# A change to a kernel

A Trainium2 kernel in Tile for eight cores. Each change is traced through the code before it is run; then its result is given, and at the end why.

## The reference

~~~python
import numpy as np
import jax
import jax.numpy as jnp
def _softmax(x, axis=-1):
    return jax.nn.softmax(x, axis=axis)
def _gelu(x):
    return jax.nn.gelu(x, approximate=True)
def _silu(x):
    return jax.nn.silu(x)
def _sigmoid(x):
    return jax.nn.sigmoid(x)
def _layernorm(x, axis=-1, eps=1e-05):
    m = jnp.mean(x, axis=axis, keepdims=True)
    v = jnp.var(x, axis=axis, keepdims=True)
    return (x - m) / jnp.sqrt(v + eps)
def _scatter_add(tgt, idx, src, axis=0):
    return tgt.at[idx].add(src)
def _segment_sum(src, seg, n):
    return jax.ops.segment_sum(src, seg, n)
kernel_name = 'mk_recurrent_d1_jaxref_r4_f7f2bd'
def setup_float32(seed: int=0):
    np.random.seed(seed)
    _w = jnp.asarray
    def _L0_attn_setup():
        import jax, jax.numpy as jnp
        import numpy as np
        B, S, HMODEL = (2, 1024, 512)
        NH, HD, K = (16, 128, 4)
        RMS_EPS = 1e-05
        L2_EPS = 1e-06
        def causal_conv_silu(x, w):
            Kw = w.shape[1]
            xp = jnp.pad(x, ((0, 0), (Kw - 1, 0), (0, 0)))
            out = sum((w[:, i] * xp[:, i:i + x.shape[1], :] for i in range(Kw)))
            return jax.nn.silu(out)
        def l2norm(x):
            return x * jax.lax.rsqrt(jnp.sum(x * x, axis=-1, keepdims=True) + L2_EPS)
        key = jax.random.key(0)
        ks = jax.random.split(key, 10)
        def p(k, shape, std=0.02):
            return jax.random.normal(k, shape, jnp.float32) * std
        return {'x': jax.random.normal(ks[0], (B, S, HMODEL), jnp.float32), 'Wq': p(ks[1], (NH * HD, HMODEL)), 'Wk': p(ks[2], (NH * HD, HMODEL)), 'Wv': p(ks[3], (NH * HD, HMODEL)), 'Wb': p(ks[4], (NH, HMODEL)), 'Wo': p(ks[5], (HMODEL, NH * HD)), 'conv_q': p(ks[6], (NH * HD, K), 0.3), 'conv_k': p(ks[7], (NH * HD, K), 0.3), 'conv_v': p(ks[8], (NH * HD, K), 0.3), 'rms_w': jnp.ones((HD,), jnp.float32)}
    _L0_attn_in = _L0_attn_setup()
    def _L0_ffn_setup():
        import jax, jax.numpy as jnp
        import numpy as np
        DIM_IN = 512
        DIM_HIDDEN = 2048
        key = jax.random.key(0)
        k_x, k_g, k_u, k_d = jax.random.split(key, 4)
        s_in = 1.0 / np.sqrt(DIM_IN)
        s_hid = 1.0 / np.sqrt(DIM_HIDDEN)
        x = jax.random.normal(k_x, (4, 512, DIM_IN), dtype=jnp.float32)
        w_gate = jax.random.uniform(k_g, (DIM_HIDDEN, DIM_IN), jnp.float32, -s_in, s_in)
        w_up = jax.random.uniform(k_u, (DIM_HIDDEN, DIM_IN), jnp.float32, -s_in, s_in)
        w_down = jax.random.uniform(k_d, (DIM_IN, DIM_HIDDEN), jnp.float32, -s_hid, s_hid)
        return {'x': x, 'w_gate': w_gate, 'w_up': w_up, 'w_down': w_down}
    _L0_ffn_in = _L0_ffn_setup()
    _d = {'L0_attn_x': _L0_attn_in['x'], 'L0_attn_Wq': _L0_attn_in['Wq'], 'L0_attn_Wk': _L0_attn_in['Wk'], 'L0_attn_Wv': _L0_attn_in['Wv'], 'L0_attn_Wb': _L0_attn_in['Wb'], 'L0_attn_Wo': _L0_attn_in['Wo'], 'L0_attn_conv_q': _L0_attn_in['conv_q'], 'L0_attn_conv_k': _L0_attn_in['conv_k'], 'L0_attn_conv_v': _L0_attn_in['conv_v'], 'L0_attn_rms_w': _L0_attn_in['rms_w'], 'L0_ffn_w_gate': _L0_ffn_in['w_gate'], 'L0_ffn_w_up': _L0_ffn_in['w_up'], 'L0_ffn_w_down': _L0_ffn_in['w_down']}
    _x0 = _d['L0_attn_x']
    _d['L0_attn_x'] = jax.random.normal(jax.random.fold_in(jax.random.key(0), 1), (2, 1024, 512), dtype=_x0.dtype)
    del _x0
    return _d
def reference_float32(L0_attn_x, L0_attn_Wq, L0_attn_Wk, L0_attn_Wv, L0_attn_Wb, L0_attn_Wo, L0_attn_conv_q, L0_attn_conv_k, L0_attn_conv_v, L0_attn_rms_w, L0_ffn_w_gate, L0_ffn_w_up, L0_ffn_w_down):
    def _L0_attn_ref(x, Wq, Wk, Wv, Wb, Wo, conv_q, conv_k, conv_v, rms_w):
        import jax, jax.numpy as jnp
        import numpy as np
        B, S, HMODEL = (2, 1024, 512)
        NH, HD, K = (16, 128, 4)
        RMS_EPS = 1e-05
        L2_EPS = 1e-06
        def causal_conv_silu(x, w):
            Kw = w.shape[1]
            xp = jnp.pad(x, ((0, 0), (Kw - 1, 0), (0, 0)))
            out = sum((w[:, i] * xp[:, i:i + x.shape[1], :] for i in range(Kw)))
            return jax.nn.silu(out)
        def l2norm(x):
            return x * jax.lax.rsqrt(jnp.sum(x * x, axis=-1, keepdims=True) + L2_EPS)
        b, s, _ = x.shape
        nh = Wb.shape[0]
        hd = Wq.shape[0] // nh
        q = causal_conv_silu(x @ Wq.T, conv_q)
        k = causal_conv_silu(x @ Wk.T, conv_k)
        v = causal_conv_silu(x @ Wv.T, conv_v)
        q = q.reshape(b, s, nh, hd)
        k = k.reshape(b, s, nh, hd)
        v = v.reshape(b, s, nh, hd)
        beta = jax.nn.sigmoid(x @ Wb.T)
        q = l2norm(q) * hd ** (-0.5)
        k = l2norm(k)
        qT = jnp.moveaxis(q, 1, 0)
        kT = jnp.moveaxis(k, 1, 0)
        vT = jnp.moveaxis(v, 1, 0)
        bT = jnp.moveaxis(beta, 1, 0)
        def step(state, inp):
            qt, kt, vt, bt = inp
            pred = jnp.einsum('bhd,bhdv->bhv', kt, state)
            delta = bt[..., None] * (vt - pred)
            state = state + jnp.einsum('bhd,bhv->bhdv', kt, delta)
            ot = jnp.einsum('bhd,bhdv->bhv', qt, state)
            return (state, ot)
        s0 = jnp.zeros((b, nh, hd, hd), x.dtype)
        _, o = jax.lax.scan(step, s0, (qT, kT, vT, bT))
        o = jnp.moveaxis(o, 0, 1)
        o = o * jax.lax.rsqrt(jnp.mean(o * o, axis=-1, keepdims=True) + RMS_EPS) * rms_w
        o = o.reshape(b, s, nh * hd) @ Wo.T
        return o
    def _L0_ffn_ref(x, w_gate, w_up, w_down):
        import jax, jax.numpy as jnp
        import numpy as np
        DIM_IN = 512
        DIM_HIDDEN = 2048
        gate = jnp.einsum('bsd,hd->bsh', x, w_gate)
        up = jnp.einsum('bsd,hd->bsh', x, w_up)
        gated = jax.nn.silu(gate) * up
        return jnp.einsum('bsh,dh->bsd', gated, w_down)
    x = L0_attn_x
    xn = _layernorm(x, axis=-1)
    s = _L0_attn_ref(xn, L0_attn_Wq, L0_attn_Wk, L0_attn_Wv, L0_attn_Wb, L0_attn_Wo, L0_attn_conv_q, L0_attn_conv_k, L0_attn_conv_v, L0_attn_rms_w)
    g = _silu(_L0_ffn_ref(xn, L0_ffn_w_gate, L0_ffn_w_up, L0_ffn_w_down))
    x = x + s * g
    return x
_drawn_inputs = setup_float32
def setup_float32(seed=0):
    import zlib
    import numpy as np
    out = dict(_drawn_inputs(seed))
    spreads = {'L0_attn_rms_w': (1.0, 0.6)}
    factors = {'L0_attn_Wb': 4.337}
    for name, (base, spread) in spreads.items():
        noise = np.random.default_rng([zlib.crc32(name.encode()), seed]).standard_normal(out[name].shape)
        drawn = base * np.exp(spread * noise) if base else spread * noise
        out[name] = jnp.asarray(drawn.astype(out[name].dtype))
    for name, factor in factors.items():
        out[name] = (out[name] * factor).astype(out[name].dtype)
    return out
def setup_inputs():
    return {k: jnp.asarray(v).astype(jnp.bfloat16) for k, v in setup_float32(0).items()}
def reference(**inputs):
    out = reference_float32(**{k: v.astype(jnp.float32) for k, v in inputs.items()})
    return jax.tree.map(lambda v: v.astype(jnp.bfloat16), out)
~~~

## The kernel

This version passes the check below. Parts that the changes do not touch are left out, as marked.

~~~python
import numpy as np
import ml_dtypes
import concourse.tile as tile
import concourse.bass as bass
from concourse import mybir
from contextlib import ExitStack
BF = mybir.dt.bfloat16
F32 = mybir.dt.float32
A = mybir.ActivationFunctionType
OP = mybir.AluOpType
PSUM = bass.MemoryType.PSUM
DRAM = bass.MemoryType.DRAM
NH = 4
HALF = 512
GROUPS = [list(range(8))]
COLS = [[(0, 512)], [(0, 256), (256, 512)]]
def input_shard_spec():
    hs = ("core_b", "hbm")
    return {
        "L0_attn_Wq": (hs, None),
        "L0_attn_Wk": (hs, None),
        "L0_attn_Wv": (hs, None),
        "L0_attn_Wb": (hs, None),
        "L0_attn_conv_q": (hs, None),
        "L0_attn_conv_k": (hs, None),
        "L0_attn_conv_v": (hs, None),
    }
def _constants():
    p = np.arange(128)
    ident = np.eye(128, dtype=np.float32)
    id32 = (p[:, None] % 32 == np.arange(32)[None, :]).astype(np.float32)
    s, t = p[:, None], p[None, :]
    up = -(s < t).astype(np.float32)
    mt = (s <= t).astype(np.float32)
    gsel = (p[:, None] // 32 == np.arange(4)[None, :]).astype(np.float32)
    tt, ss = p[:, None] % 32, np.arange(32)[None, :]
    mk = [((((tt ^ ss) >> l) == 1) & (tt > ss)).astype(np.float32) for l in range(5)]
    bd = (p[:, None] // 32 == p[None, :] // 32).astype(np.float32)
    return np.concatenate([ident, id32, up, mt, gsel] + mk + [bd], axis=1).astype(ml_dtypes.bfloat16)
class Buf:
    def __init__(self, pool):
        self.pool, self.users, self.slot = pool, [], None
class Task:
    def __init__(self, opts, fn, deps, bufs, lat, n):
        self.n = 2 * n
        self.opts, self.fn, self.deps, self.bufs, self.lat = opts, fn, deps, bufs, lat
        self.succ, self.prio, self.start, self.end, self.eng = [], 0.0, None, None, None
class Plan:
    def __init__(self, pools, ready):
        self.tasks, self.pools, self.free = [], {k: [0.0] * n for k, n in pools.items()}, dict(ready)
        self.words, self.block = 70, 0.0
        self.bank = {}
    def add(self, opts, fn, deps=(), bufs=(), lat=0.0, n=4, bias=0.0):
        t = Task(opts, fn, [d for d in deps if d is not None], list(bufs), lat, n)
        t.bias = bias
        for d in t.deps:
            d.succ.append(t)
        for b in t.bufs:
            b.users.append(t)
        self.tasks.append(t)
        return t
    BLOCK, REFILL = 256, 3.65
    def fetch(self, t, now):
        if "T" not in t.opts:
            return 0.0, self.block
        room = self.BLOCK - self.words % self.BLOCK
        if t.n < room:
            return 0.0, self.block
        cross = now + t.opts["T"] * room / t.n
        begin = max(cross, self.block + self.REFILL)
        return begin - cross, begin
    GAP = {"T": 0.2, "A": 0.16, "V": 0.15, "P": 0.08, "D": 0.16, "X": 0.0}
    BANKS = ("ps", "sp")
    @staticmethod
    def edge(d, e):
        if d.eng == e and e == "T":
            return 0.0
        if d.lat:
            return d.lat
        return 0.2 if d.eng == "T" else 0.08 if d.eng == "P" else 0.16
    def solve(self):
# ... lines 82 to 87 left out
        while nleft:
            started, nxt = False, []
            avail.sort(key=lambda t: -t.prio)
            for e in self.free:
# ... lines 92 to 97 left out
                for t in cands:
# ... lines 99 to 142 left out
                    nleft -= 1
                    started = True
                    break
            if not started:
                nxt = [x for x in nxt if x > now + eps]
                assert nxt, ("plan is stuck", [(t.fn.__name__, sorted(t.opts), [b.pool for b in t.bufs if b.slot is None]) for t in avail],
                             {k: v for k, v in self.pools.items()})
                now = min(nxt)
        return order
def kernel(tc, ins, outs):
    E = mybir.EngineType
    with tc.manual_schedule(engines={E.PE, E.Activation, E.DVE, E.Pool, E.SP}):
        _body(tc, ins, outs)
def _body(tc, ins, outs):
    nc = tc.nc
    out = outs[0]
    V, S, G, PE = nc.vector, nc.scalar, nc.gpsimd, nc.tensor
    cb_np = _constants()
    cb_d = nc.inline_tensor(cb_np, name="cbt")
    with ExitStack() as ctx:
        P = ctx.enter_context(tc.tile_pool(name="persist", bufs=1))
        PD = ctx.enter_context(tc.tile_pool(name="bounce", bufs=1, space=DRAM))
        PP = ctx.enter_context(tc.tile_pool(name="banks", bufs=1, space=PSUM))
# ... lines 166 to 168 left out
        cb = P.tile([128, 708], BF, name="cb")
# ... lines 170 to 173 left out
        wT = P.tile([128, 3, 4, 512], BF, name="wT")
        WI = {"k": 0, "v": 1, "q": 2}
        AQ = P.tile([128, 32, 128], BF, name="AQ")
        xs = [AQ[:, 16 * h:16 * h + 16, :].rearrange("p (a b) c -> p a (b c)", a=4) for h in range(2)]
        cw = P.tile([128, 3, 4, 4], BF, name="cw")
        KTa = P.tile([128, 5, NH, 128], BF, name="KTa")
        wb = KTa[0:4, 0].rearrange("p a b -> p (a b)")
        rmsw_b = P.tile([128, 1], BF, name="rmsw_b")
        xo = P.tile([128, 2, 512], BF, name="xo")
        zc = P.tile([128, 6], BF, name="zc")
        V.memset(zc[:], 0.0)
        scr = [PD.tile([128, 2, 1027], BF, name=f"scr{j}") for j in range(4)]
        def load_x(h, t, n):
            nc.sync.dma_start(out=xs[h][:, t:t + n],
                              in_=xf[bass.ds(boff + h * HALF + t * 128, n * 128), :].rearrange("(t p) d -> p t d", p=128))
# ... lines 189 to 204 left out
        wgT = P.tile([128, 4, 2048], BF, name="wgT")
        wuT = P.tile([128, 4, 2048], BF, name="wuT")
        wdT = P.tile([128, 16, 512], BF, name="wdT")
        woT = P.tile([128, 16, 512], BF, name="woT")
        ones = P.tile([128, 1], BF, name="ones")
        zeros = P.tile([128, 128], BF, name="zeros")
        G_half = P.tile([128, 16], F32, name="phalf")
        mhalf = P.tile([128, 4], F32, name="mhalf")
        V.memset(ones[:], 1.0)
        V.memset(zeros[:], 0.0)
        G.memset(mhalf[:], -0.5)
        G.memset(G_half[:], 0.5)
        warm = P.tile([128, 1], BF, name="warm")
        S.activation(out=warm[:], in_=ones[:], func=A.Silu)
        xnT = P.tile([128, 4, 1024], BF, name="xnT")
        hT = xnT[:].rearrange("p a (b c) -> p (a b) c", c=256)
        xoT = P.tile([128, 4, 256], BF, name="xoT")
        snd0 = wT[:, 0].rearrange("p a (b c) -> p (a b c)", c=64).rearrange("p (s h t) -> p s h t", s=8, h=4)
        rcv0 = wT[:, 1].rearrange("p a (b c) -> p (a b c)", c=64).rearrange("p (s h t) -> p s h t", s=8, h=4)
        gt = wT[:, 2, 0:2]
        ym = [wT[:, 2, 2], wT[:, 2, 3]]
        QT = P.tile([128, NH, 1024], BF, name="QT")
        Kh = P.tile([128, 8, NH, 128], BF, name="Kh")
        Vh = P.tile([128, 8, NH, 128], BF, name="Vh")
        epq = P.tile([128, 8, NH], F32, name="epq")
        sb = P.tile([128, 8, NH], F32, name="sb")
        be = P.tile([128, 8, NH], F32, name="be")
        th = P.tile([128, 8, NH], F32, name="th")
        ssk = P.tile([128, 8, NH], F32, name="ssk")
        se = P.tile([128, 8, NH], F32, name="se")
        rk = P.tile([128, 8, NH], F32, name="rk")
        sk = P.tile([128, 8, NH], F32, name="sk")
        so = P.tile([128, 8, NH], F32, name="so")
        s2 = P.tile([128, 8, NH], F32, name="s2")
        ro = P.tile([128, 8, NH], F32, name="ro")
        halo = P.tile([128, 4, 3], BF, name="halo")
        Wd = P.tile([128, NH, 4, 128], BF, name="Wd")
        Wst = P.tile([128, 32, 32], BF, name="Wst")
        KT = [KTa[:, c] for c in range(5)] + [Wd[:, c] for c in range(3)]
        wbT = P.tile([128, 4, 4], BF, name="wbT")
        rmsw = P.tile([128, 1], F32, name="rmsw")
        cwf = P.tile([128, 4, 4], F32, name="cwf")
        cwm = P.tile([128, 4, 8, 4], BF, name="cwm")
        cst = P.tile([128, 32], BF, name="cst")
        jk = P.tile([128, 128], BF, name="jk")
        jv = P.tile([128, 128], BF, name="jv")
        mv = P.tile([128, 10, 2], F32, name="mv")
        lst = P.tile([128, 10, 6], F32, name="lst")
        lve = P.tile([128, 10], F32, name="lve")
        lrs = P.tile([128, 10], F32, name="lrs")
        shapes = {
            "pre": ([128, 4, 515], 2), "stk": ([128, 2, 4, HALF], 3), "kv": ([128, 4, 128], 3), "AD": ([128, 8, 128], 2),
            "xn": ([128, 512], 3), "AK": ([128, 8, 128], 2), "Tt": ([128, 8, 128], 3),
            "TL": ([128, 8, 64], 2), "Yc": ([128, 8, 32], 3), "Tc": ([128, 8, 32], 4),
            "TTc": ([128, 8, 32], 4), "R": ([128, NH, 128], 2), "U": ([128, NH, 128], 3), "Sn": ([128, NH, 128], 4),
            "On": ([128, NH, 128], 2),
        }
        slots = {k: [P.tile(sh, BF, name=f"{k}_{i}") for i in range(n)] for k, (sh, n) in shapes.items()}
        slots["ps"] = [PP.tile([128, 512], F32, name=f"bank{i}") for i in range(7)]
        Sp = PP.tile([128, NH, 128], F32, name="Sp")
        plan = Plan({k: len(v) for k, v in slots.items()}, {"T": 0.6, "A": 3.0, "V": 0.6, "P": 0.6, "D": 16.0, "X": 0.0})
        add = plan.add
        def B(b):
            return slots[b.pool][b.slot]
        def F(b, *shape):
            v = B(b)[:]
            return v if not shape else v.rearrange("p (a b) -> p a b", a=shape[0])
        def H(b, n):
            return B(b)[:].bitcast(BF)[:, 0:512].rearrange("p (a b) -> p a b", a=n)
        def copy(e, dst, src, scale=None):
            if e == "A":
                S.activation(out=dst, in_=src, func=A.Copy, scale=1.0 if scale is None else scale)
            elif scale is None:
                (V if e == "V" else G).tensor_copy(out=dst, in_=src)
            else:
                V.tensor_scalar(out=dst, in0=src, scalar1=scale, scalar2=None, op0=OP.mult)
        EV = {"A": 0.5, "V": 0.62}
        EH = {"A": 0.29, "V": 0.35}
        EB = {"V": 0.35, "A": 0.5}
        def at(t):
            k = add({"X": 0.0}, lambda e: None, lat=t)
            return k
        def load(o, i):
            return add({"D": 2.12}, lambda e: nc.sync.dma_start_transpose(out=o, in_=i), lat=2.0)
        zer = []
        for k, eng in (("Tt", {"P": 0.9, "V": 0.6}), ("TL", {"P": 0.4})):
            zer.append([add(eng, lambda e, s=s: (V if e == "V" else G).memset(s[:], 0.0)) for s in slots[k]])
        cbl, cwl, wbl = at(3.5), at(4.5), at(5.0)
        def f_wb(b):
            for kc in range(4):
                PE.transpose(B(b)[:].bitcast(BF)[:, kc * 4:kc * 4 + 4], wb[:, kc * 128:(kc + 1) * 128], cb[0:4, 0:4])
        b = Buf("ps")
        t = add({"T": 0.4}, lambda e, b=b: f_wb(b), [wbl, cbl], [b])
        wbT_t = add({"V": 0.1}, lambda e, b=b: V.tensor_copy(out=wbT[:].rearrange("p a b -> p (a b)"), in_=B(b)[:].bitcast(BF)[:, 0:16]), [t], [b])
        rmsw_t = add({"V": 0.1}, lambda e: V.tensor_copy(out=rmsw[:], in_=rmsw_b[:]), [at(8.0)])
        t = add({"V": 0.1}, lambda e: V.tensor_copy(out=cwf[:], in_=cw[:, 1]), [cwl])
        Wd_t = []
        for h in range(NH):
            def f_wd(e, h=h):
                for k in range(4):
                    (V if e == "V" else G).tensor_scalar(out=Wd[:, h, k, :], in0=ident, scalar1=cwf[:, h, k:k + 1], scalar2=None, op0=OP.mult)
            Wd_t.append(add({"V": 0.66, "P": 2.3}, f_wd, [t, cbl]))
        def f_cwm(e):
            for k in range(4):
                for jj, j in enumerate((0, 2)):
                    (V if e == "V" else G).tensor_tensor(out=cwm[:, k, 4 * jj:4 * jj + 4], in0=cw[:, j, :, k].unsqueeze(2).to_broadcast([128, 4, 4]),
                                    in1=gsel.unsqueeze(1).to_broadcast([128, 4, 4]), op=OP.mult)
        t = add({"V": 0.7, "P": 2.2}, f_cwm, [cwl, cbl])
        b = Buf("ps")
        def f_pc(b):
            for k in range(4):
                PE.matmul(B(b)[32 * k:32 * k + 32, 0:32], lhsT=id32, rhs=cwm[:, k].rearrange("p a b -> p (a b)"), start=True, stop=True)
        t = add({"T": 0.2}, lambda e, b=b: f_pc(b), [t], [b])
        t = add({"V": 0.12}, lambda e, b=b: V.tensor_copy(out=cst[:], in_=B(b)[:, 0:32]), [t], [b])
        Wst_t = add({"V": 1.2, "P": 2.5}, lambda e: (V if e == "V" else G).tensor_tensor(
            out=Wst[:], in0=id32.unsqueeze(1).to_broadcast([128, 32, 32]),
            in1=cst[:].unsqueeze(2).to_broadcast([128, 32, 32]), op=OP.mult), [t])
        def ln(src, i, ld, dst):
            def f_st(e):
                V.bn_stats(out=lst[:, i, :], in_=src)
                V.bn_aggr(out=mv[:, i, :], in_=lst[:, i, :])
            t1 = add({"V": 0.82}, f_st, [ld])
            def f_rs(e):
                G.tensor_scalar(out=lve[:, i:i + 1], in0=mv[:, i, 1:2], scalar1=1e-5, scalar2=None, op0=OP.add)
                G.tensor_tensor(out=lrs[:, i:i + 1], in0=lve[:, i:i + 1], in1=mhalf[:, 0:1], op=OP.pow)
            t2 = add({"P": 0.8}, f_rs, [t1])
            xb = Buf("xn")
            t4 = add({"V": 0.33}, lambda e: V.tensor_scalar(out=B(xb)[:], in0=src, scalar1=mv[:, i, 0:1], scalar2=lrs[:, i:i + 1],
                                                           op0=OP.subtract, op1=OP.mult), [t2], [xb])
            pb = Buf("ps")
            def f_tr(e):
                for kc in range(4):
                    PE.transpose(H(pb, 4)[:, kc, :], B(xb)[:, kc * 128:(kc + 1) * 128], ident)
            t5 = add({"T": 0.28 if i >= 4 else 0.43}, f_tr, [t4, cbl], [xb, pb])
            return add(EB, lambda e: copy(e, dst, H(pb, 4)), [t5], [pb])
        ldx = [at(4.0), at(4.5), at(5.0), at(5.5)] + [at(8.6)] * 4
        xT = [ln(xs[c // 4][:, c % 4], c, ldx[c], xnT[:, :, c * 128:(c + 1) * 128]) for c in range(8)]
        ldo = at(16.0)
        oT = [ln(xo[:, i], 8 + i, ldo, xoT[:, :, i * 128:(i + 1) * 128]) for i in range(2)]
        ldw = {"k": at(6.8), "v": at(10.8), "q": at(12.8)}
        sb_t = []
        for hf in range(2):
            b = Buf("ps")
            def f_pb(e, b=b, hf=hf):
                for i in range(4):
                    c = 4 * hf + i
                    for kc in range(4):
                        PE.matmul(B(b)[:, i * 4:i * 4 + 4], lhsT=xnT[:, kc, c * 128:(c + 1) * 128], rhs=wbT[:, kc, :],
                                  start=(kc == 0), stop=(kc == 3))
            t = add({"T": 0.45}, f_pb, xT[4 * hf:4 * hf + 4] + [wbT_t], [b], n=16)
            pbt = t
            sl = slice(4 * hf, 4 * hf + 4)
            t = add({"A": 0.2}, lambda e, b=b, sl=sl: S.activation(out=th[:, sl].rearrange("p a b -> p (a b)"), in_=B(b)[:, 0:16],
                                                                  func=A.Tanh, scale=0.5), [t], [b])
            t = add({"V": 0.07}, lambda e, sl=sl: V.tensor_scalar(out=be[:, sl], in0=th[:, sl], scalar1=0.5, scalar2=0.5, op0=OP.mult, op1=OP.add), [t])
            for u in range(2):
                s_ = slice(4 * hf + 2 * u, 4 * hf + 2 * u + 2)
                sb_t += [add({"P": 1.63}, lambda e, s_=s_: G.tensor_tensor(out=sb[:, s_].rearrange("p a b -> p (a b)"),
                                                                          in0=be[:, s_].rearrange("p a b -> p (a b)"),
                                                                          in1=G_half[:, 0:8], op=OP.pow), [t])] * 2
        xnT_readers = [pbt]
        def project(n, hf):
            pre = Buf("pre")
            res, pr_t = [], {}
            for h in range(NH):
                b = Buf("ps")
                t = None
                for k in range(2):
                    if n == "k" and hf == 0:
                        def f_pr(e, b=b, h=h, k=k):
                            for kc in range(4):
                                PE.matmul(B(b)[:, 256 * k:256 * k + 256], lhsT=wT[:, WI[n], kc, h * 128:(h + 1) * 128],
                                          rhs=xnT[:, kc, 256 * k:256 * k + 256], start=(kc == 0), stop=(kc == 3))
                        pr_t.setdefault(h, []).append(add({"T": 0.56}, f_pr, xT[2 * k:2 * k + 2] + [ldw[n]], [b, pre], n=4))
                        t = pr_t[h]
                    else:
                        def f_pr(e, b=b, h=h, k=k):
                            for kc in (2 * k, 2 * k + 1):
                                PE.matmul(B(b)[:], lhsT=wT[:, WI[n], kc, h * 128:(h + 1) * 128], rhs=xnT[:, kc, hf * HALF:(hf + 1) * HALF],
                                          start=(kc == 0), stop=(kc == 3))
                        t = [add({"T": 0.53}, f_pr, xT[4 * hf:4 * hf + 4] + [ldw[n]] + (t or []), [b, pre], n=2)]
                xnT_readers.extend(t)
                res.append(add(EV, lambda e, b=b, h=h: copy(e, B(pre)[:, h, 3:515], B(b)[:]), t, [b, pre]))
            return pre, res
        halo_t = add({"V": 0.07}, lambda e: V.memset(halo[:], 0.0))
        Kh_t, KT_t, AK_b, AK_t, AD_b, AD_t = [], [], [], [], [], []
        cv_t = []
        def restack(pre, res, extra, Ds, width, c0, src, n=None):
            got = []
            for hp in range(2):
                D = Ds[hp]
                def f_wr(e, D=D, hp=hp):
                    o = D[:, :, 0:515] if n is None else D[:, :, 3 + c0:3 + c0 + HALF]
                    nc.sync.dma_start(out=o, in_=src(hp))
# ... lines 399 to 402 left out
                    def f_rd(e, st=st, D=D, g=g):
                        base = D[32 * g:32 * g + 32, :, c0:c0 + HALF]
                        nc.sync.dma_start(out=B(st)[:, :, g, :],
                                          in_=bass.AP(base.tensor, base.offset, [[1, 4], [2 * width, 32], [width, 2], [1, HALF]]))
# ... lines 407 to 413 left out
            hd = add({"V": 0.08}, lambda e: V.tensor_copy(out=B(pre)[:, :, 0:3], in_=halo[:]), [halo_t], [pre])
            if hf == 0:
                halo_t = add({"V": 0.08}, lambda e: V.tensor_copy(out=halo[:], in_=B(pre)[:, :, 512:515]), res + [hd], [pre])
# ... lines 417 to 419 left out
                def f_cv(e, b=b, i=i):
                    for h in range(NH):
                        for k in range(4):
                            PE.matmul(F(b, 4)[:, h, :], lhsT=B(pre)[:, h, i * 128 + k:i * 128 + k + 128], rhs=Wd[:, h, k, :],
                                      start=(k == 0), stop=(k == 3))
# ... lines 425 to 429 left out
                    def f_ss(e, kb=kb, c=c, p=p):
                        for h in (2 * p, 2 * p + 1):
                            if e == "V":
                                V.scalar_tensor_tensor(out=jv[:], in0=B(kb)[:, h, :], scalar=1.0, in1=B(kb)[:, h, :], op0=OP.mult,
                                                       op1=OP.mult, accum_out=ssk[:, c, h:h + 1])
                            else:
                                S.activation(out=jk[:], in_=B(kb)[:, h, :], func=A.Square, accum_out=ssk[:, c, h:h + 1])
                    ss.append(add({"V": 0.55, "A": 0.6}, f_ss, [t], [kb]))
                def f_rk(e, c=c):
                    G.tensor_scalar(out=se[:, c, :], in0=ssk[:, c, :], scalar1=1e-6, scalar2=None, op0=OP.add)
                    G.tensor_tensor(out=rk[:, c, :], in0=se[:, c, :], in1=mhalf[:], op=OP.pow)
                    G.tensor_tensor(out=sk[:, c, :], in0=rk[:, c, :], in1=sb[:, c, :], op=OP.mult)
                t = add({"P": 1.5}, f_rk, ss + [sb_t[c]])
                def f_kh(e, kb=kb, c=c):
                    for h in range(NH):
                        copy(e, Kh[:, c, h, :], B(kb)[:, h, :], sk[:, c, h:h + 1])
# ... lines 446 to 454 left out
                def f_kt(e, b=b, c=c):
                    for h in range(NH):
                        PE.transpose(H(b, 4)[:, h, :], Kh[:, c, h, :], ident)
# ... lines 458 to 461 left out
                def f_kk(e, b=b, kt=kt):
                    for h in range(NH):
                        PE.matmul(F(b, 4)[:, h, :], lhsT=kt[:, h, :], rhs=kt[:, h, :], start=True, stop=True)
                ak = AK_b[-1]
                t = add({"T": 0.28}, f_kk, [t], [b, ak, AD_b[-1]])
                t = add({"V": 0.62}, lambda e, b=b, ak=ak, c=c: V.tensor_tensor(
                    out=B(ak)[:, 4 * (c % 2):4 * (c % 2) + 4, :], in0=F(b, 4), in1=upm.unsqueeze(1).to_broadcast([128, NH, 128]),
                    op=OP.mult), [t], [b, ak])
                AK_t.append(t)
                AD_t.append(add({"V": 0.37, "P": 1.15} if hf == 0 else {"P": 1.15}, lambda e, ak=ak, ad=AD_b[-1], c=c: (V if e == "V" else G).tensor_tensor(
                    out=B(ad)[:, 4 * (c % 2):4 * (c % 2) + 4, :], in0=B(ak)[:, 4 * (c % 2):4 * (c % 2) + 4, :],
                    in1=bdm.unsqueeze(1).to_broadcast([128, NH, 128]), op=OP.mult), [t], [ak, AD_b[-1]]))
        def stacked(n, hf):
            pre, res = project(n, hf)
            D = scr[2 * "vq".index(n):2 * "vq".index(n) + 2]
            return restack(pre, res, None, D, 1027, hf * HALF, lambda hp: B(pre)[:, 2 * hp:2 * hp + 2, 3:515], n)
        Vh_t = [[] for _ in range(8)]
        QT_t = [[] for _ in range(2)]
        epq_t = [[] for _ in range(2)]
        def values(hf):
            for hp, (st, rd) in enumerate(stacked("v", hf)):
                for u in range(2):
                    b, kb = Buf("ps"), Buf("kv")
                    def f_cv(e, b=b, st=st, u=u, hp=hp):
                        for cc in range(2):
                            for h in range(2):
                                for g in range(4):
                                    i = 2 * u + cc
                                    PE.matmul(F(b, 4)[:, 2 * cc + h, 32 * g:32 * g + 32], lhsT=B(st)[:, h, g, i * 128:i * 128 + 128],
                                              rhs=Wst[:, 16 + (2 * hp + h) * 4 + g, :], start=True, stop=True)
                    t = add({"T": 0.5}, f_cv, rd + [Wst_t], [b, st, kb], n=16)
                    t = add({"A": 0.5}, lambda e, b=b, kb=kb: S.activation(out=B(kb)[:], in_=F(b, 4), func=A.Silu), [t], [b, kb])
                    def f_vh(e, kb=kb, u=u, hp=hp):
                        for cc in range(2):
                            c = 4 * hf + 2 * u + cc
                            for h in range(2):
                                (V if e == "V" else G).tensor_scalar(out=Vh[:, c, 2 * hp + h, :], in0=B(kb)[:, 2 * cc + h, :],
                                                                     scalar1=sb[:, c, 2 * hp + h:2 * hp + h + 1], scalar2=None, op0=OP.mult)
                    t = add({"P": 2.35, "V": 0.66}, f_vh, [t, sb_t[4 * hf + 2 * u]], [kb])
                    for cc in range(2):
                        Vh_t[4 * hf + 2 * u + cc].append(t)
        def queries(hf):
            for hp, (st, rd) in enumerate(stacked("q", hf)):
                for hh in range(2):
                    h = 2 * hp + hh
                    b, qb, b2 = Buf("ps"), Buf("xn"), Buf("ps")
                    def f_cv(e, b=b, st=st, h=h, hh=hh):
                        for g in range(4):
                            PE.matmul(B(b)[32 * g:32 * g + 32, :], lhsT=Wst[:, h * 4 + g, :], rhs=B(st)[:, hh, g, :], start=True, stop=True)
                    t = add({"T": 0.3}, f_cv, rd + [Wst_t], [b, st])
                    q_ = QT[:, h, hf * HALF:(hf + 1) * HALF]
                    t = add({"A": 0.5}, lambda e, b=b, q_=q_: S.activation(out=q_, in_=B(b)[:], func=A.Silu), [t], [b])
                    QT_t[hf].append(t)
                    t = add({"P": 1.15}, lambda e, qb=qb, q_=q_: (V if e == "V" else G).tensor_tensor(
                        out=B(qb)[:], in0=q_, in1=q_, op=OP.mult), [t], [qb])
                    def f_qs(e, qb=qb, b2=b2):
                        for i in range(4):
                            PE.matmul(B(b2)[:, i:i + 1], lhsT=B(qb)[:, i * 128:(i + 1) * 128], rhs=ones[:], start=True, stop=True)
                    t = add({"T": 0.15}, f_qs, [t], [qb, b2])
                    epq_t[hf].append(add({"V": 0.1}, lambda e, b2=b2, h=h: V.tensor_scalar(
                        out=epq[:, 4 * hf:4 * hf + 4, h], in0=B(b2)[:, 0:4], scalar1=1e-6, scalar2=128e-5, op0=OP.add, op1=OP.mult), [t], [b2]))
        AQ_t = [None] * 8
        def gramq(c):
            b = Buf("ps")
            def f_kq(e):
                for h in range(NH):
                    PE.matmul(F(b, 4)[:, h, :], lhsT=KT[c][:, h, :], rhs=QT[:, h, c * 128:c * 128 + 128], start=True, stop=True)
            t = add({"T": 0.28}, f_kq, [KT_t[c]] + QT_t[c // 4], [b])
            aq = AQ[:, 4 * c:4 * c + 4, :]
            if c % 2 == 0:
                AQ_t[c] = add({"V": 0.62}, lambda e: V.tensor_tensor(out=aq, in0=F(b, 4), in1=mtm.unsqueeze(1).to_broadcast([128, NH, 128]),
                                                                    op=OP.mult), [t] + xT, [b])
            else:
                t = add({"A": 0.5}, lambda e: copy(e, aq, F(b, 4)), [t] + xT, [b])
                AQ_t[c] = add({"P": 1.15}, lambda e: G.tensor_tensor(out=aq, in0=aq, in1=mtm.unsqueeze(1).to_broadcast([128, NH, 128]),
                                                                    op=OP.mult), [t])
        Tt_b, Tt_t = [], []
        blk = lambda t, i, q: t[32 * i:32 * i + 32, q, :]
        def inverse(g):
            ak, ad, tt, tl, acc = AK_b[g], AD_b[g], Buf("Tt"), Buf("TL"), Buf("ps")
            na = lambda i, q, j: B(ak)[32 * i:32 * i + 32, q, 32 * j:32 * j + 32]
            X = lambda: B(acc)[:, 0:256]
            X3 = lambda: X().rearrange("p (a b) -> p a b", a=8)
            ready = AD_t[2 * g:2 * g + 2]
            t0 = add({"T": 0.2}, lambda e: PE.matmul(X(), lhsT=ident, rhs=id32.unsqueeze(1).to_broadcast([128, 8, 32]), start=True, stop=True,
                                                     skip_group_check=True), [cbl] + ready, [acc, tt, tl], n=1)
            c_b = t_b = tc_t = tt_t = None
            for l in range(5):
                yb, yc, nc_b, nt_b = Buf("ps"), Buf("Yc"), Buf("Tc"), Buf("TTc")
                def f_y(e, yb=yb, c_b=c_b):
                    for q in range(8):
                        PE.matmul(F(yb, 16)[:, q, :], lhsT=B(ad)[:, q, :], rhs=id32 if c_b is None else B(c_b)[:, q, :],
                                  start=True, stop=True)
                t = add({"T": 0.26}, f_y, ready + [tc_t], [yb, yc, ad] + ([c_b] if c_b else []), n=8)
                t = add({"V": 0.35}, lambda e, yb=yb, yc=yc, l=l: V.tensor_tensor(
                    out=B(yc)[:], in0=F(yb, 16)[:, 0:8], in1=mk[l].unsqueeze(1).to_broadcast([128, 8, 32]), op=OP.mult), [t], [yb, yc])
                def f_x(e, yc=yc, t_b=t_b):
                    if t_b is None:
                        PE.matmul(X(), lhsT=ident, rhs=B(yc)[:].rearrange("p a b -> p (a b)"), start=False, stop=True, skip_group_check=True)
                        return
                    for q in range(8):
                        for i in range(4):
                            PE.matmul(blk(X3(), i, q), lhsT=blk(B(t_b), i, q), rhs=blk(B(yc), i, q), start=False, stop=True,
                                      skip_group_check=True)
                t = add({"T": 0.26 if l else 0.15}, f_x, [t, tt_t, t0], [yc, acc, nc_b, nt_b] + ([t_b] if t_b else []), n=32 if l else 1)
                tc_t = add(EH, lambda e, n=nc_b: copy(e, B(n)[:], X3()), [t], [acc, nc_b])
                tt_t = add({"V": 0.34}, lambda e, n=nc_b, m=nt_b: V.transpose(out=B(m)[:].rearrange("p a b -> p (a b)"),
                                                                             in_=B(n)[:].rearrange("p a b -> p (a b)")), [tc_t], [nc_b, nt_b])
                c_b, t_b = nc_b, nt_b
            def f_d(e, t_b=t_b):
                for i in range(4):
                    copy(e, B(tt)[32 * i:32 * i + 32, :, 32 * i:32 * i + 32], B(t_b)[32 * i:32 * i + 32])
            def f_l(e, c_b=c_b):
                for i in range(2):
                    copy(e, B(tl)[32 * i:32 * i + 32, :, 32 * i:32 * i + 32], B(c_b)[32 * i:32 * i + 32])
            d1 = add({"P": 1.2, "V": 0.6}, f_d, [tt_t] + zer[0], [tt, t_b])
            d2 = add({"P": 0.6, "V": 0.3}, f_l, [tc_t] + zer[1], [tl, c_b])
            yb, yc, xb = Buf("ps"), Buf("Yc"), Buf("ps")
            def f_y2(e, c_b=c_b):
                for q in range(8):
                    for i in (0, 2):
                        PE.matmul(blk(F(yb, 16), i + 1, q), lhsT=na(i, q, i + 1), rhs=blk(B(c_b), i, q), start=True, stop=True,
                                  tile_position=(32 * i, 32 * i + 32))
            t = add({"T": 0.28}, f_y2, [tc_t], [yb, yc, ak, c_b], n=16)
            e1 = add(EH, lambda e: copy(e, B(yc)[32:64], F(yb, 16)[32:64, 0:8]), [t], [yb, yc])
            e2 = add(EH, lambda e: copy(e, B(yc)[96:128], F(yb, 16)[96:128, 0:8]), [t], [yb, yc])
            def f_x2(e, t_b=t_b):
                for q in range(8):
                    PE.matmul(blk(F(xb, 16), 1, q), lhsT=blk(B(t_b), 1, q), rhs=blk(B(yc), 1, q), start=True, stop=True)
                    for i in (1, 3):
                        PE.matmul(blk(F(xb, 16), i - 1, q), lhsT=blk(B(yc), i, q), rhs=blk(B(t_b), i, q), start=True, stop=True,
                                  tile_position=(32 * i, 32 * i - 32))
            t = add({"T": 0.4}, f_x2, [e1, e2, tt_t], [xb, yc, t_b], n=24)
            a1 = add(EH, lambda e: copy(e, B(tl)[32:64, :, 0:32], F(xb, 16)[32:64, 0:8]), [t, d2], [xb, tl])
            a2 = add(EH, lambda e: copy(e, B(tt)[64:96, :, 96:128], F(xb, 16)[64:96, 0:8]), [t, d1], [xb, tt])
            a3 = add(EH, lambda e: copy(e, B(tt)[0:32, :, 32:64], F(xb, 16)[0:32, 0:8]), [t, d1], [xb, tt])
            b1, y6, b2 = Buf("ps"), tl, Buf("ps")
            def f_y6(e):
                for q in range(8):
                    PE.matmul(F(b1, 8)[64:128, q, :], lhsT=B(ak)[0:64, q, 64:128], rhs=B(tl)[0:64, q, :], start=True, stop=True,
                              tile_position=(0, 64))
            t = add({"T": 0.4}, f_y6, [a1, d2], [b1, ak, tl], n=8)
            t = add(EV, lambda e: copy(e, B(y6)[64:128], F(b1, 8)[64:128]), [t], [b1, y6])
            def f_x6(e):
                for q in range(8):
                    PE.matmul(F(b2, 8)[0:64, q, :], lhsT=B(y6)[64:128, q, :], rhs=B(tt)[64:128, q, 64:128], start=True, stop=True,
                              tile_position=(64, 0))
            t = add({"T": 0.4}, f_x6, [t, a2, d1], [b2, y6, tt], n=8)
            t = add(EV, lambda e: copy(e, B(tt)[0:64, :, 64:128], F(b2, 8)[0:64]), [t], [b2, tt])
            Tt_b.append(tt)
            Tt_t.append([t, a3])
        sp0 = add({"T": 0.3}, lambda e: PE.matmul(Sp[:].rearrange("p a b -> p (a b)"), lhsT=zeros[:], rhs=xnT[:, 0, 0:512], start=True, stop=True,
                                                  skip_group_check=True), xT[0:4])
        xnT_readers.append(sp0)
        st = {"S": None, "t": [None, None]}
        snd_t = [None] * 8
        late = {}
        def scan(c):
            g, o = c // 2, 4 * (c % 2)
            tt, tts = Tt_b[g], Tt_t[g]
            Sb, St = st["S"], st["t"]
            pu, U = Buf("ps"), Buf("U")
            if Sb is not None:
                pk, R = Buf("ps"), Buf("R")
            ut, Sn, nt = [], Buf("Sn"), [None, None]
            for p in range(2):
                hs = (2 * p, 2 * p + 1)
                sl = slice(2 * p, 2 * p + 2)
                t = None
                if Sb is not None:
                    def f_k(e, hs=hs):
                        for h in hs:
                            PE.matmul(F(pk, 4)[:, h, :], lhsT=KT[c][:, h, :], rhs=B(Sb)[:, h, :], start=True, stop=True)
                    t = add({"T": 0.15}, f_k, [KT_t[c], St[p]], [pk, R, Sb], n=2)
                    t = add({"V": 0.35}, lambda e, sl=sl: V.tensor_tensor(out=B(R)[:, sl], in0=Vh[:, c, sl], in1=F(pk, 4)[:, sl], op=OP.subtract),
                            [t] + Vh_t[c], [pk, R])
                def f_u(e, hs=hs):
                    for h in hs:
                        PE.matmul(F(pu, 4)[:, h, :], lhsT=B(tt)[:, o + h, :], rhs=Vh[:, c, h, :] if Sb is None else B(R)[:, h, :],
                                  start=True, stop=True)
                t = add({"T": 0.15}, f_u, tts + Vh_t[c] + [t], [pu, U, tt] + ([R] if Sb else []), n=2)
                t = add(EH, lambda e, sl=sl: copy(e, B(U)[:, sl], F(pu, 4)[:, sl]), [t], [pu, U])
                ut.append(t)
                if c < 7:
                    def f_s(e, hs=hs):
                        for h in hs:
                            PE.matmul(Sp[:, h, :], lhsT=Kh[:, c, h, :], rhs=B(U)[:, h, :], start=False, stop=True, skip_group_check=True)
                    t = add({"T": 0.15}, f_s, [t, sp0, St[p], Kh_t[c]], [U, Sn], n=2)
                    nt[p] = add(EH, lambda e, sl=sl: copy(e, B(Sn)[:, sl], Sp[:, sl]), [t], [Sn])
            st["S"], st["t"] = (Sn, nt) if c < 7 else (None, None)
            po, On = Buf("ps"), Buf("On")
            def f_o(e):
                for h in range(NH):
                    if Sb is not None:
                        PE.matmul(F(po, 4)[:, h, :], lhsT=QT[:, h, c * 128:(c + 1) * 128], rhs=B(Sb)[:, h, :], start=True, stop=False)
                    PE.matmul(F(po, 4)[:, h, :], lhsT=AQ[:, 4 * c + h, :], rhs=B(U)[:, h, :], start=(Sb is None), stop=True)
            t = add({"T": 0.55}, f_o, ut + [AQ_t[c]] + (St if Sb else []) + QT_t[c // 4], [po, On, U] + ([Sb] if Sb else []), n=8)
            sq_t = []
            for p in range(2):
                def f_sq(e, p=p):
                    for h in (2 * p, 2 * p + 1):
                        S.activation(out=jk[:], in_=F(po, 4)[:, h, :], func=A.Square, accum_out=so[:, c, h:h + 1])
                sq_t.append(add({"A": 0.57}, f_sq, [t], [po]))
            t = add({"V": 0.07}, lambda e: V.scalar_tensor_tensor(out=s2[:, c, :], in0=so[:, c, :], scalar=1.0 / 128, in1=epq[:, c, :],
                                                                 op0=OP.mult, op1=OP.add), sq_t + epq_t[c // 4])
            t = add({"P": 0.98}, lambda e: G.tensor_tensor(out=ro[:, c, :], in0=s2[:, c, :], in1=mhalf[:], op=OP.pow), [t])
            on_t = []
            for p in range(2):
                def f_on(e, p=p):
                    for h in (2 * p, 2 * p + 1):
                        copy(e, B(On)[:, h, :], F(po, 4)[:, h, :], ro[:, c, h:h + 1])
                on_t.append(add({"A": 0.52, "V": 0.54}, f_on, [t], [po, On]))
            pt = Buf("ps")
            def f_ot(e):
                for h in range(NH):
                    PE.transpose(H(pt, 4)[:, h, :], B(On)[:, h, :], ident)
            t = add({"T": 0.28}, f_ot, on_t, [pt, On])
            hf, ci = c // 4, c % 4
            def f_sn(e):
                copy(e, snd(hf)[:, 2 * ci:2 * ci + 2].rearrange("p s h t -> p h s t"),
                     H(pt, 4).rearrange("p h (s t) -> p h s t", s=2), rmsw[:, 0:1])
            snd_t[c] = add({"V": 0.42, "A": 0.62}, f_sn, [t, rmsw_t] + late["projs"], [pt] + ([late["sndb"]] if hf else []))
        def part(b):
            return B(b)[:].rearrange("p a b -> p (a b)")[:, 0:2048].rearrange("p (s h t) -> p s h t", s=8, h=4)
        def snd(hf):
            return part(late["sndb"]) if hf else snd0
        def rcv(hf):
            return part(late["rcvb"]) if hf else rcv0
        gt_t, dn_t = [], []
        def ffn():
            hts = []
            for m in range(16):
                b = Buf("ps")
                ts = []
                for u, w in enumerate((wgT, wuT)):
                    def f_g(e, u=u, w=w, b=b, m=m):
                        for kc in range(4):
                            PE.matmul(F(b, 2)[:, u, :], lhsT=w[:, kc, m * 128:(m + 1) * 128], rhs=xoT[:, kc, :],
                                      start=(kc == 0), stop=(kc == 3))
                    ts.append(add({"T": 0.52}, f_g, oT + [late["w"][("g", "u")[u], m // 4]], [b]))
                t = add({"A": 0.29}, lambda e, b=b, m=m: S.activation(out=hT[:, m, :], in_=F(b, 2)[:, 0, :], func=A.Silu),
                        [ts[0]] + late["projs"], [b])
                hts.append(add({"V": 0.36}, lambda e, b=b, m=m: V.tensor_tensor(out=hT[:, m, :], in0=F(b, 2)[:, 1, :], in1=hT[:, m, :], op=OP.mult),
                               [t, ts[1]], [b]))
            late["hts"] = hts
        def down(i, after=None):
            b, t, hts = Buf("ps"), after, late["hts"]
            for p in range(8):
                def f_d(e, b=b, p=p, i=i):
                    for m in (2 * p, 2 * p + 1):
                        PE.matmul(B(b)[:], lhsT=hT[:, m, i * 128:(i + 1) * 128], rhs=wdT[:, m, :], start=(m == 0), stop=(m == 15))
                t = add({"T": 0.53}, f_d, hts[2 * p:2 * p + 2] + [late["w"]["d", p // 2], t], [b], n=2)
            dn_t.append(t)
            gt_t.append(add({"A": 0.5}, lambda e, b=b, i=i: S.activation(out=gt[:, i, :], in_=B(b)[:], func=A.Silu), [t] + late["projs"], [b]))
        def tail(hf):
            sb_, rb_ = ([late["sndb"]], [late["rcvb"]]) if hf else ([], [])
            def f_x(e):
                with tc.collective(replica_groups=GROUPS, shared_outs=[rcv(hf)], sems=1) as cc:
                    (sem,) = cc.sems
                    inc = cc.remote_dma_broadcast_einops(rcv(hf).rearrange("p r h t -> p r (h t)"), snd(hf).rearrange("p s h t -> p s (h t)"),
                                                         remote_sem=sem, rearrange="R p S f -> S p R f")
                    cc.wait_inc(sem, inc, acquire=[rcv(hf)])
# ... lines 724 to 726 left out
            for ci, (c0, c1) in enumerate(COLS[hf]):
                n = c1 - c0
                b, sg, ygb = Buf("ps"), Buf("xn"), late["yg"][hf]
                t = late["wo"][0] if ci else dn_t[hf]
                for p in range(4):
                    def f_w(e, p=p, b=b, c0=c0, c1=c1, n=n):
                        for k in range(4 * p, 4 * p + 4):
                            for a in range(2):
                                PE.matmul(B(b)[64 * a:64 * a + 64, 0:n], lhsT=rcv(hf)[:, 4 * a + k // 4, k % 4, :], rhs=woT[:, k, c0:c1],
                                          start=(k == 0), stop=(k == 15), tile_position=(0, 64 * a), skip_group_check=True)
                    t = add({"T": 1.16 * n / 512}, f_w, [x, t], [b] + rb_, n=8)
                late["wo"] = [t]
                t = add({"V": 0.06 + 0.56 * n / 512}, lambda e, b=b, sg=sg, c0=c0, c1=c1, n=n: V.tensor_tensor(
                    out=B(sg)[:, 0:n], in0=B(b)[:, 0:n], in1=gt[:, hf, c0:c1], op=OP.mult), [t, gt_t[hf]], [b, sg])
                t = add({"V": 0.06 + 0.3 * n / 512}, lambda e, sg=sg, c0=c0, c1=c1, n=n: V.tensor_tensor(
                    out=ym[hf][:, c0:c1], in0=B(sg)[:, 0:n], in1=xo[:, hf, c0:c1], op=OP.add), [t], [sg])
                def yg(ygb=ygb, c0=c0, c1=c1):
                    return B(ygb)[:].rearrange("p a b c -> p (a b c)")[:, 8 * c0:8 * c1].rearrange("p (r d) -> p r d", r=8)
                def f_g(e, yg=yg, c0=c0, c1=c1):
                    with tc.collective(replica_groups=GROUPS, shared_outs=[yg()], sems=1) as cc:
                        (sem,) = cc.sems
                        inc = cc.remote_dma_broadcast_einops(yg(), ym[hf][:, c0:c1], remote_sem=sem, repeat="R p f -> S p R f")
                        cc.wait_inc(sem, inc, acquire=[yg()])
# ... lines 750 to 759 left out
        queries(1)
        late["projs"] = xnT_readers
        late["sndb"], late["rcvb"] = Buf("pre"), Buf("pre")
        late["yg"] = [Buf("stk"), Buf("stk")]
# ... lines 764 to 786 left out
~~~

## The check

Each version is built for the chip and then run in the instruction-level simulator with its race detector on. The run must end, and the outputs must be finite and agree with the reference within bounds. A version can fail by a data race, a semaphore race, a deadlock, NaN or inf, wrong values, a read of memory that it has not written, or a refusal by the build. The simulator fills memory that was never written with NaN and refuses most reads of bytes that still belong to an earlier tile. Tile gives a tile its slot at its first write; tiles of one tag take their slots in the order in which the code first writes them, while other ready work may be reordered; a deadlock over slots is found when the kernel is built.

## Change 1, to the kernel above

~~~diff
--- before.py
+++ after.py
@@ -260,8 +260,8 @@
             "On": ([128, NH, 128], 2),
         }
         slots = {k: [P.tile(sh, BF, name=f"{k}_{i}") for i in range(n)] for k, (sh, n) in shapes.items()}
-        slots["ps"] = [PP.tile([128, 512], F32, name=f"bank{i}") for i in range(7)]
-        Sp = PP.tile([128, NH, 128], F32, name="Sp")
+        slots["ps"] = [PP.tile([128, 512], F32, name=f"bank{i}") for i in range(6)]
+        slots["sp"] = [PP.tile([128, 2, 2, 128], F32, name=f"Sp{p}") for p in range(2)]
         plan = Plan({k: len(v) for k, v in slots.items()}, {"T": 0.6, "A": 3.0, "V": 0.6, "P": 0.6, "D": 16.0, "X": 0.0})
         add = plan.add
         def B(b):
@@ -610,9 +610,10 @@
             t = add(EV, lambda e: copy(e, B(tt)[0:64, :, 64:128], F(b2, 8)[0:64]), [t], [b2, tt])
             Tt_b.append(tt)
             Tt_t.append([t, a3])
-        sp0 = add({"T": 0.3}, lambda e: PE.matmul(Sp[:].rearrange("p a b -> p (a b)"), lhsT=zeros[:], rhs=xnT[:, 0, 0:512], start=True, stop=True,
-                                                  skip_group_check=True), xT[0:4])
-        xnT_readers.append(sp0)
+        sp = [Buf("sp") for p in range(2)]
+        sp0 = [add({"T": 0.3}, lambda e, p=p: PE.matmul(B(sp[p])[:].rearrange("p a b c -> p (a b c)"), lhsT=zeros[:], rhs=xnT[:, 0, 0:512],
+                                                        start=True, stop=True, skip_group_check=True), xT[0:4], [sp[p]], n=1) for p in range(2)]
+        xnT_readers.extend(sp0)
         st = {"S": None, "t": [None, None]}
         snd_t = [None] * 8
         late = {}
@@ -620,34 +621,34 @@
             g, o = c // 2, 4 * (c % 2)
             tt, tts = Tt_b[g], Tt_t[g]
             Sb, St = st["S"], st["t"]
-            pu, U = Buf("ps"), Buf("U")
+            U = Buf("U")
             if Sb is not None:
-                pk, R = Buf("ps"), Buf("R")
+                R = Buf("R")
             ut, Sn, nt = [], Buf("Sn"), [None, None]
             for p in range(2):
                 hs = (2 * p, 2 * p + 1)
                 sl = slice(2 * p, 2 * p + 2)
                 t = None
                 if Sb is not None:
-                    def f_k(e, hs=hs):
+                    def f_k(e, hs=hs, p=p):
                         for h in hs:
-                            PE.matmul(F(pk, 4)[:, h, :], lhsT=KT[c][:, h, :], rhs=B(Sb)[:, h, :], start=True, stop=True)
-                    t = add({"T": 0.15}, f_k, [KT_t[c], St[p]], [pk, R, Sb], n=2)
-                    t = add({"V": 0.35}, lambda e, sl=sl: V.tensor_tensor(out=B(R)[:, sl], in0=Vh[:, c, sl], in1=F(pk, 4)[:, sl], op=OP.subtract),
-                            [t] + Vh_t[c], [pk, R])
-                def f_u(e, hs=hs):
+                            PE.matmul(B(sp[p])[:, 1, h % 2, :], lhsT=KT[c][:, h, :], rhs=B(Sb)[:, h, :], start=True, stop=True, skip_group_check=True)
+                    t = add({"T": 0.15}, f_k, [KT_t[c], St[p]], [sp[p], R, Sb], n=2)
+                    t = add({"V": 0.35}, lambda e, sl=sl, p=p: V.tensor_tensor(out=B(R)[:, sl], in0=Vh[:, c, sl], in1=B(sp[p])[:, 1], op=OP.subtract),
+                            [t] + Vh_t[c], [sp[p], R])
+                def f_u(e, hs=hs, p=p):
                     for h in hs:
-                        PE.matmul(F(pu, 4)[:, h, :], lhsT=B(tt)[:, o + h, :], rhs=Vh[:, c, h, :] if Sb is None else B(R)[:, h, :],
-                                  start=True, stop=True)
-                t = add({"T": 0.15}, f_u, tts + Vh_t[c] + [t], [pu, U, tt] + ([R] if Sb else []), n=2)
-                t = add(EH, lambda e, sl=sl: copy(e, B(U)[:, sl], F(pu, 4)[:, sl]), [t], [pu, U])
+                        PE.matmul(B(sp[p])[:, 1, h % 2, :], lhsT=B(tt)[:, o + h, :], rhs=Vh[:, c, h, :] if Sb is None else B(R)[:, h, :],
+                                  start=True, stop=True, skip_group_check=True)
+                t = add({"T": 0.15}, f_u, tts + Vh_t[c] + [t, sp0[p]], [sp[p], U, tt] + ([R] if Sb else []), n=2)
+                t = add(EH, lambda e, sl=sl, p=p: copy(e, B(U)[:, sl], B(sp[p])[:, 1]), [t], [sp[p], U])
                 ut.append(t)
                 if c < 7:
-                    def f_s(e, hs=hs):
+                    def f_s(e, hs=hs, p=p):
                         for h in hs:
-                            PE.matmul(Sp[:, h, :], lhsT=Kh[:, c, h, :], rhs=B(U)[:, h, :], start=False, stop=True, skip_group_check=True)
-                    t = add({"T": 0.15}, f_s, [t, sp0, St[p], Kh_t[c]], [U, Sn], n=2)
-                    nt[p] = add(EH, lambda e, sl=sl: copy(e, B(Sn)[:, sl], Sp[:, sl]), [t], [Sn])
+                            PE.matmul(B(sp[p])[:, 0, h % 2, :], lhsT=Kh[:, c, h, :], rhs=B(U)[:, h, :], start=False, stop=True, skip_group_check=True)
+                    t = add({"T": 0.15}, f_s, [t, sp0[p], St[p], Kh_t[c]], [sp[p], U, Sn], n=2)
+                    nt[p] = add(EH, lambda e, sl=sl, p=p: copy(e, B(Sn)[:, sl], B(sp[p])[:, 0]), [t], [sp[p], Sn])
             st["S"], st["t"] = (Sn, nt) if c < 7 else (None, None)
             po, On = Buf("ps"), Buf("On")
             def f_o(e):
~~~

### Trace

1. Hunks in order.
   (a) `slots["ps"]` drops from 7 banks to 6. The tile `Sp` of `[128, NH, 128]` goes, and `slots["sp"]` brings two tiles `[128, 2, 2, 128]` F32.
   (b) `sp0` becomes a list of two zero matmuls, one into each `B(sp[p])`, with `n=1`. `xnT_readers` is extended by both.
   (c) In `scan`, the bufs `pu` and `pk` go. `f_k` and `f_u` write `B(sp[p])[:, 1, h % 2, :]`, and the V subtract and the U copy read `B(sp[p])[:, 1]`. `f_s` writes `B(sp[p])[:, 0, h % 2, :]`, and the Sn copy reads `B(sp[p])[:, 0]`. `skip_group_check=True` is added to `f_k` and `f_u`.

2. Space. Each sp tile holds 2*2*128 = 512 fp32 per partition, which is 2048 bytes, exactly one bank. The banks are 6 + 2 = 8. Before, they were 7 + 1 = 8. PSUM has 8 banks per partition, so the allocation fits with none spare. No SBUF tile changes.

3. Slots of the plan. Do two `Buf("sp")` always get slots? There are two slots and two Bufs, and every user is added before the plan is solved. A Buf that stays held through c = 7 takes nothing from anyone else. The slot code inside `solve` is left out. `BANKS = ("ps", "sp")` already names the pool, and `Plan({k: len(v) ...})` builds its free list from `slots`, so "sp" exists there with two entries.

4. Could 6 "ps" banks leave the plan stuck? Before, a `scan` chunk took `pu`, `pk`, `po` and `pt`; now it takes `po` and `pt`. In `inverse`, `acc` is held across the five levels while one `yb` at a time joins it, and later come `xb`, `b1` and `b2`. A `project` task takes one bank per head and gives it up after the evacuating copy. The printed lines show no set of tasks that holds six banks while each asks for another. The selection code is left out, so this remains a small open risk.

5. Shapes. For p = 0, `hs` is (0, 1) and h % 2 gives 0, 1. For p = 1, `hs` is (2, 3) and h % 2 gives 0, 1. `B(sp[p])[:, 1]` is `[128, 2, 128]`, matching `B(R)[:, sl]`, `Vh[:, c, sl]` and `B(U)[:, sl]`. The zero matmul streams 512 columns of `xnT[:, 0, 0:512]` into 512 columns of one bank. The subtract has one PSUM input, `B(sp[p])[:, 1]`, beside `Vh` in SBUF, which VectorE may take. Every operand is legal.

6. Is the scratch half overwritten too early? For c = 1, p = 0: `f_k` writes columns 256..511, V reads them into R, and `f_u` depends on that V task through `t`. The U copy depends on `f_u`, and `f_s` on the U copy. The next chunk's `f_k` lists `St[p]`, the Sn copy after `f_s`. So the chain f_k, V, f_u, copy, f_s, copy is serial within one bank, and neither an overwrite of unread data nor a bank collision follows from it. For c = 0 there is no `f_k`, and `f_u` lists `sp0[p]`. That closes the first trip.

7. The accumulate bits. Does the state half still accumulate now that it shares a bank with matmuls that use `start=True`? According to the Trainium skill on PSUM, a `first_mm` matmul clears the has_written bits of the whole 2 KiB bank over the quadrants it writes, whichever columns it names, and leaves the data. A later matmul without that flag adds only where the bit is set and overwrites where it is clear. `f_k` and `f_u` carry `start=True` and write all 128 partitions, so all four quadrants of the bank lose their bits, including columns 0..255.

8. Run chunk 0, p = 0. `sp0[0]` writes zeros in 512 columns, and all bits are set. `f_u` for h = 0 (`start=True`) clears every bit and sets columns 256..383; for h = 1 it clears again and sets columns 384..511. Columns 0..255 have clear bits and data 0. `f_s` with `start=False` overwrites them with K0ᵀU0. Since the old data were zero, that value is right, and Sn for chunk 0 is right.

9. Run chunk 1, p = 0. After `f_s` of chunk 0 the bits of columns 0..255 were set. `f_k` for h = 0 with `start=True` clears them; `f_k` h = 1, `f_u` h = 0 and h = 1 clear them again. `f_s` with `start=False` then finds clear bits and stores K1ᵀU1 in place of K0ᵀU0 + K1ᵀU1. The Sn copy carries a state without chunk 0.

10. Middle and last trips. At c = 4 the same four `start=True` matmuls come before `f_s`, so Sn after chunk 4 holds chunk 4 alone. At c = 7 there is no `f_s`, but `f_k` and `f_o` read the Sn of c = 6, which holds chunk 6 alone. p = 1 goes the same way in its own bank. Chunks 0 and 1 still get the right incoming state; chunks 2 to 7 do not.

11. Does `skip_group_check=True` or `stop=True` rescue the bits? The first names a group check, and nothing printed makes it change the flag that the matmul carries. The second, `last_mm`, has no observable effect according to the Trainium skill. No re-add of the old state exists: `copy(e, B(Sn)[:, sl], B(sp[p])[:, 0])` is a plain copy. In the old form `Sp` had its own bank, where only `sp0` used `start=True`, so the bits stayed set for the whole scan.

12. Other shared banks. `f_o` finishes each head's pair before the next head's `start=True`, and the `acc` bank of `inverse` sees one `start=True` only. Neither loses a partial sum.

13. Is the error visible? The recurrence in the reference adds each step to `state`, and `ot` reads it. With old chunks dropped, `pred` and `o` change for tokens 256 and later, both in `f_k`'s correction and in `f_o`'s term with `QT`. The output is `x + s * g`, so the error reaches it scaled by g. Per head, o is renormalised, so its direction error remains. The numbers stay finite, since ssk and s2 keep their epsilons.

14. Weighing. Order, space and shapes hold on the printed lines. Certain on every schedule is the loss of the carried state from chunk 1's `f_s` on, which raises no error and leaves finite numbers. Possible but unsupported is a stuck plan with six banks. The main doubt is whether the damped error exceeds the bounds. Forecast: the run should end cleanly with values that disagree with the reference.

Verdict before the run: it gives wrong values (chance of passing: 8 in 100).

### Result

The version gave wrong values.

~~~text
AssertionError: relative error 5.771632e-02 > 2e-2
assert 0.05771631831755031 < 0.02
~~~

## Trying a fix

Steps 7, 9 and 10 hold. The relative error 5.771632e-02, above 2e-2, is the state dropped when `f_k` and `f_u` clear the shared bank's bits. A repair must put the old state back before `f_s` adds; an identity matmul of `Sb` keeps one bank per pair.

~~~diff
--- before.py
+++ after.py
@@ -647,6 +647,9 @@
                     def f_s(e, hs=hs, p=p):
                         for h in hs:
-                            PE.matmul(B(sp[p])[:, 0, h % 2, :], lhsT=Kh[:, c, h, :], rhs=B(U)[:, h, :], start=False, stop=True, skip_group_check=True)
-                    t = add({"T": 0.15}, f_s, [t, sp0[p], St[p], Kh_t[c]], [sp[p], U, Sn], n=2)
+                            if Sb is not None:
+                                PE.matmul(B(sp[p])[:, 0, h % 2, :], lhsT=ident, rhs=B(Sb)[:, h, :], start=True, stop=False, skip_group_check=True)
+                            PE.matmul(B(sp[p])[:, 0, h % 2, :], lhsT=Kh[:, c, h, :], rhs=B(U)[:, h, :], start=(Sb is None), stop=True, skip_group_check=True)
+                    t = add({"T": 0.15 if Sb is None else 0.28}, f_s, [t, sp0[p], St[p], Kh_t[c]], [sp[p], U, Sn] + ([Sb] if Sb else []),
+                            n=2 if Sb is None else 4)
                     nt[p] = add(EH, lambda e, sl=sl, p=p: copy(e, B(Sn)[:, sl], B(sp[p])[:, 0]), [t], [sp[p], Sn])
             st["S"], st["t"] = (Sn, nt) if c < 7 else (None, None)
~~~

Each head's pair in `f_s` now starts with the old state and adds its chunk at once, so no `start=True` falls between them; the next head's start clears bits of finished sums only. `St[p]` orders the read of `Sb`, and the buffer list holds its slot. PSUM stays at eight banks. New risk: the state is rounded to bf16 at each chunk, small beside 2e-2. The changed plan and six banks add a little doubt. Chance of passing: 90 in 100.

The patched version passed the check.

The run confirms that restoring the old state inside `f_s` brings the values within the bounds; the patched version was not run on a chip. The patch cures the fault and keeps one bank per pair. It gives up the fp32 sum across chunks, since `Sb` is bf16, and adds two identity matmuls to `f_s` in chunks 1 to 6. In chunk 0 no old state is added. The word "must" in the try is too strong: with `f_k` and `f_u` in banks apart from the state, as before the change, nothing would have to be put back, at the cost of more banks. The matmuls of `sp0` no longer supply anything that is read.

## Why change 1 failed

The rule that decides the case is on the Trainium skill's PSUM page: the written bits are cleared over the whole 2 KiB bank on the quadrants written, whichever columns the matmul names. Before the change, `pu` and `pk` lay in other banks than `Sp`, where `sp0` alone started a group. A chip would be harmed too: the page reports this clearing as measured on trn2, with no error raised (this kernel on a chip: not run).

The trace in hindsight. The forecast was right. Steps 7 and 9 decided it, and both hold. Recounted: 2*2*128 fp32 is 2048 bytes, 6 + 2 is 8 banks, and chunk 2 begins at token 256, as steps 2 and 13 use. Step 4, on six banks, rested on the left-out part of `solve`; the run reached the comparison, so the plan was not stuck, and the patched version passed with six banks as well. The doubt in step 14, whether the damped error exceeds the bound, is settled: 0.0577 against 0.02.

To carry over. When a change puts other matmuls into a PSUM bank that holds a long-running `start=False` sum, look for any `start=True` on the same quadrants between two additions: disjoint columns do not protect the sum.
